# A change to a kernel

A Trainium2 kernel in raw Bass. Each change is traced through the code before it is run; then its result is given, and at the end why.

## The inputs

From the reference program:

~~~python
kernel_name = 'mk_seq_preln_d2_jaxref_r8_5db1d4'
~~~

The reference program's inputs, by name, type and shape:

~~~text
L0_attn_x: float32 [4, 512, 256]
L0_attn_Wq: float32 [256, 256]
L0_attn_bq: float32 [256]
L0_attn_Wkv: float32 [32, 256]
L0_attn_bkv: float32 [32]
L0_ffn_gate_w: float32 [2, 256]
L0_ffn_w_gate: float32 [2, 1024, 256]
L0_ffn_w_up: float32 [2, 1024, 256]
L0_ffn_w_down: float32 [2, 256, 1024]
L1_attn_W_xproj: float32 [48, 256]
L1_attn_W_dt: float32 [256, 32]
L1_attn_b_dt: float32 [256]
L1_attn_A_log: float32 [256, 8]
L1_attn_D_param: float32 [256]
L1_ffn_gate_w: float32 [64, 256]
L1_ffn_w_gate: float32 [64, 256, 176]
L1_ffn_w_up: float32 [64, 256, 176]
L1_ffn_w_down: float32 [64, 176, 256]
L1_ffn_sh_gate: float32 [352, 256]
L1_ffn_sh_up: float32 [352, 256]
L1_ffn_sh_down: float32 [256, 352]
~~~

## The kernel

This version passes the check below. Parts that the changes do not touch are left out, as marked.

~~~python
from contextlib import ExitStack
import concourse.bass as bass
from concourse import mybir
F32 = mybir.dt.float32
U32 = mybir.dt.uint32
I32 = mybir.dt.int32
ALU = mybir.AluOpType
ACT = mybir.ActivationFunctionType
AX = mybir.AxisListType.X
P = 128
B, L, D = 4, 512, 256
N = B * L
J = L // P
K = D // P
H, HD = 16, 16
QKV = D + 2 * HD
FF = 1024
HALF = FF // 512
S0 = J + 1
SLOTS = S0 * P
STEPS = S0 * HALF
NS = 8
# ... lines 23 to 29 stand in the diff
RING = 8
RING_IN_BIG = 5
ROW_RING = 8
FSH = 2 * F1
SH_ROWS = [128, 128, FSH - 256]
XW = D + E
ROWS = N + CAP
# ... lines 37 to 44 left out
ZS = len(LOG1P) + 1
# ... lines 46 to 49 left out
class Ring:
    def __init__(self, slots):
        self.slots, self.k, self.wide = slots, 0, False
    def next(self, uses=1):
        k = self.k
        self.free_at = k - (0 if self.wide else 1)
        self.wide = uses > 1
        self.k += uses
        return k % self.slots, k
    def so_far(self):
        return self.k
def wait_from_one(eng, sem, count):
    if not isinstance(count, int) or count > 0:
        eng.wait_ge(sem, count)
def wait_apart(eng, passed, *waits):
    for sem, value in waits:
        wait_from_one(eng, sem, value)
    if any(not isinstance(v, int) for _, v in waits):
        eng.sem_inc(passed, 1)
def build(nc, x, wq_t, bq, wkv_t, bkv, gate0, wg0_t, wu0_t, wd0_t, wx_t, wdt_t, b_dt, a_log, d_par,
          gate1_t, wg1, wu1, wd1, shg_t, shu_t, shd_t, out):
    with ExitStack() as ctx:
        def sb(name, shape, dt=F32):
            return ctx.enter_context(nc.sbuf_tensor(name, shape, dt))
        def ps(name):
            return ctx.enter_context(nc.psum_tensor(name, [P, 512], F32))
        def sem(name):
            return ctx.enter_context(nc.semaphore(name))
        x_res = sb("x_res", [P, B * J, D])
        ident = sb("ident", [P, P])
# ... lines 80 to 91 left out
        dn0 = big[:, 2 * K * 2 * FF:].rearrange("p (e c d) -> p e c d", e=2, c=8)
# ... lines 93 to 103 left out
            gu1.append(area[:, at_gu:at_dn].rearrange("p (a f) -> p a f", a=4))
            dn1.append(area[0:FC, at_dn:at_dn + 4 * D].rearrange("p (a d) -> p a d", a=4))
        w_x = sb("w_x", [P, K, R + 2 * NS])
# ... lines 107 to 113 stand in the diff
        ln_st = [sb(f"ln_st{i}", [P, J, 6]) for i in range(4)]
        ln_mv = [sb(f"ln_mv{i}", [P, J, 2]) for i in range(4)]
        ln_w = [sb(f"ln_w{i}", [P, 3, J]) for i in range(4)]
# ... lines 117 to 123 left out
        h0_t = act_buf[:, 1024:2048].rearrange("p (s f) -> p s f", s=2)
# ... lines 125 to 132 left out
        xs = in_front["xs"].rearrange("p (s d) -> p s d", s=S0)
        sig = sb("sig", [P, 2, 512])
        xf = sb("xf", [P, J, XW])
        back_t = sb("back_t", [P, K, J, P])
        y_fm = back_t[:].rearrange("p k j t -> p k (j t)")
        x_dbl = sb("x_dbl", [R + 2 * NS, L])
        bc = sb("bc", [P, 2 * NS, L])
        sp_z = sb("sp_z", [P, K, L])
# ... lines 141 to 153 stand in the diff
        top = sb("top", [P, J, 8])
# ... lines 155 to 162 stand in the diff
        at = [0]
        def carve(n):
            at[0] += n
            return area[:, at[0] - n:at[0]]
# ... lines 167 to 171 left out
        h1_t = carve(4 * P)[0:FC, :].rearrange("p (s c t) -> p s c t", s=2, c=2)
        yo = carve(2 * D).rearrange("p (s d) -> p s d", s=2)
        clear = carve(XW)
# ... lines 175 to 183 stand in the diff
        table = nc.dram_tensor("table", (ROWS, XW), F32).ap()
        odd_out = nc.dram_tensor("odd_out", (ROWS, D), F32).ap()
        x_loaded = [sem(f"x_loaded{b}") for b in range(B)]
        w_attn_loaded = sem("w_attn_loaded")
        w_ffn_loaded = sem("w_ffn_loaded")
        w_ssm_loaded = sem("w_ssm_loaded")
# ... lines 190 to 194 left out
        turn_filled = sem("turn_filled")
        turn_moved = sem("turn_moved")
        misc_filled = sem("misc_filled")
# ... lines 198 to 207 stand in the diff
        route_steps = sem("route_steps")
        route_exp = sem("route_exp")
        rows_sorted = sem("rows_sorted")
# ... lines 211 to 215 left out
        bc_stored = sem("bc_stored")
        bc_loaded = sem("bc_loaded")
        z_ready = sem("z_ready")
# ... lines 219 to 231 stand in the diff
        scores_copied = sem("scores_copied")
        top_steps = sem("top_steps")
        round_steps = sem("round_steps")
        table_stored = sem("table_stored")
        out_stored = sem("out_stored")
# ... lines 237 to 251 left out
        passed = {e: sem(f"passed_{e}") for e in ("sp", "pool", "pe", "dve")}
        order = [("F", "ffn_in"), ("B", "ssm_in"), ("R", "rounds", 0), ("A", "attn_in"), ("B", "ssm_proj"),
# ... lines 254 to 259 left out
                 ("F", "ffn", 7), ("A", "route_slots"), ("B", "ssm", 6),
                 ("F", "ffn", 8), ("B", "ssm", 7), ("F", "ffn", 9),
                 ("B", "ssm_skip"), ("R", "rounds", 1), ("B", "ssm_out"), ("F", "ffn_tail"), ("B", "gates_in"),
                 ("R", "rounds", 2), ("B", "gates"), ("B", "places"), ("B", "shared", 0), ("L", "rounds", 0),
                 ("F", "ffn_out"), ("A", "ffn_load"), ("B", "shared", 1), ("L", "rounds", 1), ("L", "rounds", 2),
                 ("L", "tables"), ("B", "shared", 2), ("N", "ssm_norm"), ("B", "shared_out")]
        order = [(*stage, 0)[0:3] for stage in order]
# ... lines 267 to 274 stand in the diff
        def run(eng, stages, skips=()):
            def turn_of(batch, sides):
                for side, name, s in order:
                    if side not in sides:
                        continue
                    for ring, uses, mine in skips:
                        if name not in mine and in_stage(uses, name, s):
                            ring.next(uses[name])
                    if name in stages:
                        stages[name](batch + AHEAD[side], s)
            batches = {"A": range(B), "F": range(B), "B": range(B), "R": range(B - 1), "L": [B - 1],
                       "N": range(B)}
            for turn_no in range(-2, B):
                turn_of(turn_no, [side for side in AHEAD if turn_no + AHEAD[side] in batches[side]])
# ... lines 289 to 299 left out
        def _(sp):
            _, misc, _, _ = rings()
            def row(v, n):
                return v.rearrange("(o n) -> o n", o=1).broadcast_to([P, n])
            xv = x.rearrange("(t p) d -> p t d", p=P)
            sp.dma_start(x_res[:, 0:J, :], xv[:, 0:J, :]).then_inc(x_loaded[0], 16)
            sp.dma_start(w_qkv[:, :, 0:D], wq_t.rearrange("(k p) n -> p k n", p=P)).then_inc(w_attn_loaded, 16)
            sp.dma_start(w_qkv[:, :, D:QKV], wkv_t.rearrange("(k p) n -> p k n", p=P)).then_inc(w_attn_loaded, 16)
            sp.dma_start(b_qkv[:, 0:D], row(bq, D)).then_inc(w_attn_loaded, 16)
            sp.dma_start(b_qkv[:, D:QKV], row(bkv, 2 * HD)).then_inc(w_attn_loaded, 16)
            sp.dma_start(g0_row[:].rearrange("p e d -> p (e d)"),
                         row(gate0.rearrange("e d -> (e d)"), 2 * D)).then_inc(w_attn_loaded, 16)
            for e in range(2):
# ... lines 313 to 315 left out
                sp.dma_start(dn0[:, e, :, :], wd0_t[e].rearrange("(c p) d -> p c d", p=P)).then_inc(w_ffn_loaded, 16)
            for b in range(1, B):
                sp.dma_start(x_res[:, b * J:(b + 1) * J, :], xv[:, b * J:(b + 1) * J, :]).then_inc(x_loaded[b], 16)
            sp.dma_start(a_col[:], a_log.rearrange("(k p) n -> p k n", p=P)).then_inc(w_ssm_loaded, 16)
# ... lines 320 to 326 stand in the diff
            sp.dma_start(w_shd[:, 0:2, :], shd_t[0:256, :].rearrange("(c p) d -> p c d", p=P)).then_inc(w_tail_loaded, 16)
            sp.dma_start(w_shd[0:SH_ROWS[2], 2, :], shd_t[256:FSH, :]).then_inc(w_tail_loaded, 16)
            def ffn_load(b, _):
                wait_apart(sp, passed["sp"], (rows_sorted, (b + 1) * 16 * J))
# ... lines 331 to 337 stand in the diff
                _, use = misc.next(1 + K)
                wait_apart(sp, passed["sp"], (misc_moved, use + 1))
                sp.dma_start(bc_dram, x_dbl[R:R + 2 * NS, :]).then_inc(bc_stored, 16)
                wait_apart(sp, passed["sp"], (bc_stored, (b + 1) * 16))
                wait_apart(sp, passed["sp"], (hc_ready, b * GROUPS))
                sp.dma_start(bc[:].rearrange("p n l -> p (n l)"),
                             bc_dram.rearrange("(o n) l -> o (n l)", o=1).broadcast_to([P, 2 * NS * L])
                             ).then_inc(bc_loaded, 16)
            def places(b, _):
                wait_apart(sp, passed["sp"], (scores_copied, b + 1))
                sp.dma_start(table[0:N, :].rearrange("(b j p) d -> p b j d", b=B, p=P)[:, b, :, :],
                             xf[:]).then_inc(table_stored, 16)
            def shared_out(b, _):
                _, use = misc.next(2)
                wait_apart(sp, passed["sp"], (misc_moved, use + 2))
                sp.dma_start(out[0:N, :].rearrange("(b j p) d -> p b j d", b=B, p=P)[:, b, :, :],
# ... lines 354 to 360 stand in the diff
                    wait_apart(sp, passed["sp"], (down1_filled, p - RING + 1))
                for g, w in ((0, wg1), (1, wu1)):
                    sp.dma_start(gu1[q % RING][:, :, g * F1:(g + 1) * F1],
# ... lines 364 to 371 left out
            run(sp, dict(ffn_load=ffn_load, ffn_out=ffn_out, ssm_proj=ssm_proj, places=places, shared_out=shared_out,
                         weights_ahead=weights_ahead),
                [(misc, MISCS, ("ssm_proj", "shared_out"))])
# ... lines 375 to 377 left out
            sp.wait_ge(out_stored, 16 * B)
            for added in rows_added:
                sp.wait_ge(added, 16 * PAIRS)
# ... lines 381 to 387 stand in the diff
            pool.wait_ge(pool_consts, 3)
            nc.gpsimd.affine_select(out=ident[:], in_=ident[:], compare_op=ALU.not_equal, fill=1.0, base=0,
# ... lines 390 to 392 left out
            for dst, pattern, base, mult in ((tok_local[:], [[P, J]], 0, 1),
# ... lines 394 to 399 left out
            pool.dma_start(sorted_dram.rearrange("(s p) d -> p s d", p=P),
                           clear[:, 0:D].unsqueeze(1).broadcast_to([P, S0, D])).then_inc(scratch_clear, 16)
            pool.dma_start(table[N:ROWS, :], clear[0:CAP, :]).then_inc(scratch_clear, 16)
            pool.dma_start(out[N:ROWS, :], clear[0:CAP, 0:D]).then_inc(scratch_clear, 16)
# ... lines 404 to 409 left out
            def route_slots(b, _):
                wait_apart(pool, passed["pool"], (ln_steps[1], (b + 1) * LN), (route_steps, (b + 1) * RT),
                           (sorted_loaded, b * 16))
                for j in range(J):
                    pool.indirect_dma_start(sorted_dram, bass.IndirectOffsetOnAxis(slot_new[:, j:j + 1], 0),
                                            xn_f[:, j, :], None).then_inc(rows_sorted, 16)
            def ffn_out(b, _):
                wait_apart(pool, passed["pool"], (slot_kept, (b + 1) * 2), (ys_stored, (b + 1) * 16))
# ... lines 418 to 449 stand in the diff
            def fetch(p):
                pool.indirect_dma_start(xg[p % ROW_RING], None, table,
                                        bass.IndirectOffsetOnAxis(idx_get[:, p:p + 1], 0)
                                        ).then_inc(xg_loaded[p % ROW_RING], 16)
            def tables(b, _):
                pool.wait_ge(ids_steps, 6)
# ... lines 456 to 463 stand in the diff
                for e in range(2):
                    wait_from_one(pool, rows_added[e], 16 * p)
                    pool.indirect_dma_start((out, odd_out)[e],
                                            bass.IndirectOffsetOnAxis(idx_add[:, 2 * p + e:2 * p + e + 1], 0),
                                            yo[e * CAP:(e + 1) * CAP, p % 2, :], None, compute_op=ALU.add
# ... lines 469 to 477 left out
        def _(pe):
            turn, misc, gu, _ = rings()
            expert_of, gu_use, h_use = {}, {}, {}
            def transposes(blocks, *ready):
                slot, use = turn.next()
                wait_apart(pe, passed["pe"], (turn_moved, use - 1), *ready)
                for col, rows, width, src in blocks:
                    mm = pe.transpose(turn_ps[slot][0:width, col:col + rows], src, ident[0:rows, 0:rows])
                mm.then_inc(turn_filled, 1)
            def turn_tiles(src, tiles):
# ... lines 488 to 490 left out
                pe.wait_ge(turn_moved, turn.so_far())
            def attn_turn(b, _):
# ... lines 493 to 497 left out
            def attn_qkv(b, _):
                for j in range(J):
                    _, use = misc.next()
                    wait_from_one(pe, misc_moved, use)
                    for k in range(K):
                        mm = pe.matmul(misc_ps[:, 0:QKV], xn_attn_t[:, k, j, :], w_qkv[:, k, :],
                                       start=(k == 0), stop=(k == K - 1))
                    mm.then_inc(misc_filled, 1)
            def route_slots(b, _):
                pe.wait_ge(route_steps, b * RT + RT_SEL)
                _, use = misc.next()
                wait_from_one(pe, misc_moved, use)
                pe.matmul(misc_ps[:, 0:J], before_me[:], rt[:, 6, 0:J], start=True, stop=True)
                pe.matmul(misc_ps[:, J:2 * J], ones[:], rt[:, 6, 0:J], start=True, stop=True).then_inc(misc_filled, 1)
            def ffn_in(b, _):
                if b == 0:
                    pe.wait_ge(w_ffn_loaded, 16 * 6)
                wait_apart(pe, passed["pe"], (route_steps, (b + 1) * RT))
# ... lines 516 to 519 left out
            def gate_up(b, s):
                j, half = s // HALF, s % HALF
                slot, use = gu.next()
                gu_use[s] = use
                wait_from_one(pe, gu_used, gu.free_at)
                for g, bank in ((0, gate_ps[slot]), (1, up_ps[slot])):
                    for k in range(K):
                        mm = pe.matmul(bank[:], xs_t[:, k, j, :],
                                       gu0[:, expert_of[j], k, g, half * 512:(half + 1) * 512],
                                       start=(k == 0), stop=(k == K - 1))
                mm.then_inc(gu_filled, 1)
            def turn_h(b, s):
# ... lines 532 to 558 stand in the diff
                turn_tiles(xf, J)
            def ssm_proj(b, _):
                _, use = misc.next()
                pe.wait_ge(misc_moved, use)
                for k in range(K):
                    mm = pe.matmul(misc_ps[0:R + 2 * NS, :], w_x[:, k, :], y_fm[:, k, :],
                                   start=(k == 0), stop=(k == K - 1))
                mm.then_inc(misc_filled, 1)
                for c in range(K):
                    _, use = misc.next()
# ... lines 569 to 576 stand in the diff
            def gates_in(b, _):
                pe.wait_ge(w_tail_loaded, 16 * 5)
                pe.wait_ge(ln_steps[3], (b + 1) * LN)
                turn_tiles(xf, J)
            def gates(b, _):
                _, use = misc.next()
                pe.wait_ge(misc_moved, use)
                for j in range(J):
                    for k in range(K):
                        mm = pe.matmul(misc_ps[:, j * E:(j + 1) * E], back_t[:, k, j, :], w_g1[:, k, :],
                                       start=(k == 0), stop=(k == K - 1))
                mm.then_inc(misc_filled, 1)
            def places(b, _):
                transposes([(j * P, P, E, marked[:, j, 0:E]) for j in range(J)], (top_steps, (b + 1) * TOP))
            def shared(b, m):
                rows = SH_ROWS[m]
                slot, use = gu.next(2 if m == 2 else 1)
                pe.wait_ge(gu_used, gu.free_at)
                for g, bank in ((0, gate_ps[slot]), (1, up_ps[slot])):
                    for k in range(K):
                        mm = pe.matmul(bank[0:rows, :], w_sh[:, k, g, m * P:m * P + rows], y_fm[:, k, :],
                                       start=(k == 0), stop=(k == K - 1))
                    if g == 1 or m == 2:
                        mm.then_inc(gu_filled, 1)
            def shared_out(b, _):
                pe.wait_ge(gu_used, gu.so_far())
                for j0 in range(0, J, 2):
                    _, use = misc.next()
                    pe.wait_ge(misc_moved, use)
                    for jj in range(2):
                        for m, rows in enumerate(SH_ROWS):
                            mm = pe.matmul(misc_ps[:, jj * D:(jj + 1) * D],
                                           hsh_t[0:rows, m, (j0 + jj) * P:(j0 + jj + 1) * P],
                                           w_shd[0:rows, m, :], start=(m == 0), stop=(m == 2))
                    mm.then_inc(misc_filled, 1)
            def tables(b, _):
                pe.wait_ge(ids_steps, 3)
# ... lines 614 to 621 stand in the diff
                for k in range(K):
                    mm = pe.transpose(turn_ps[0][:, k * P:(k + 1) * P], xg[slot][:, k * P:(k + 1) * P], ident[:])
                mm.then_inc(xg_turned, 1)
            def gate_up1(p, q, i):
# ... lines 626 to 628 left out
                for k in range(K):
                    for e in range(2):
                        mm = pe.matmul(gate_ps[q % 2][e * CAP:(e + 1) * CAP, 0:FSH],
                                       xg_t[:, q % 2, k, e * CAP:(e + 1) * CAP], gu1[q % RING][:, e * K + k, :],
                                       start=(k == 0), stop=(k == K - 1))
                mm.then_inc(gu1_filled, 1)
            def turn_h1(p, par):
                pe.wait_ge(h1_ready, p + 1)
                wait_from_one(pe, h1t_ready, p)
                for c in range(2):
                    mm = pe.transpose(turn_ps[1][0:FC, c * P:(c + 1) * P], h1[:, par, c * FC:(c + 1) * FC], ident[:])
                mm.then_inc(h1_turned, 1)
            def down1(p, slot):
# ... lines 642 to 644 left out
                for c in range(2):
                    for e in range(2):
                        mm = pe.matmul(y_ps[par][e * CAP:(e + 1) * CAP, 0:D],
                                       h1_t[:, par, c, e * CAP:(e + 1) * CAP], dn1[slot % RING][:, e * 2 + c, :],
                                       start=(c == 0), stop=(c == 1))
                mm.then_inc(down1_filled, 1)
# ... lines 651 to 664 left out
        def _(act):
            act.preload_act_table_set("exp_and_others")
            turn, misc, gu, _ = rings()
            def move_turned(out_ap, of_bank):
                slot, use = turn.next()
                act.wait_ge(turn_filled, use + 1)
                nc.scalar.copy(out_ap, of_bank(turn_ps[slot])).then_inc(turn_moved, 1)
# ... lines 672 to 676 left out
            def attn_turn(b, _):
# ... lines 678 to 684 left out
            def ffn_in(b, _):
                move_tiles(xs_t, S0)
            def half_tanh(rows, uses):
                slot, use = gu.next(uses)
                act.wait_ge(gu_filled, use + uses)
                wait_from_one(act, gu_used, gu.free_at)
                nc.scalar.activation(sig[0:rows, slot, :], gate_ps[slot][0:rows, :], ACT.Tanh, scale=0.5
                                     ).then_inc(tanh_ready, 1)
# ... lines 693 to 706 stand in the diff
            def ssm_in(b, _):
                if b == 0:
                    act.wait_ge(w_ssm_loaded, 16 * 5)
                    nc.scalar.activation(a_col[:], a_col[:], ACT.Exp).then_inc(a_ready, 1)
                move_tiles(back_t, J)
            def ssm_proj(b, _):
                _, use = misc.next(1 + K)
                act.wait_ge(misc_filled, use + 1)
                wait_from_one(act, bc_stored, b * 16)
                nc.scalar.copy(x_dbl[:], misc_ps[0:R + 2 * NS, :]).then_inc(misc_moved, 1)
            def ssm_exp(b, _):
                act.wait_ge(z_ready, (b + 1) * K)
                nc.scalar.activation(sp_e, sp_z[:], ACT.Abs).then_inc(sp_funcs, 1)
                act.wait_ge(sp_funcs, b * 2 + 1)
                nc.scalar.activation(sp_e, sp_e, ACT.Exp, scale=-1.0).then_inc(sp_funcs, 1)
            def ssm(b, g):
                c, n0 = g // (NS // GROUP), g % (NS // GROUP) * GROUP
                if n0 == 0:
                    act.wait_ge(z_steps, (b * K + c + 1) * ZS)
# ... lines 726 to 739 stand in the diff
                _, use = misc.next()
                act.wait_ge(misc_moved, use + 1)
                nc.scalar.activation(sc[:], sc[:], ACT.Exp).then_inc(gate_exp, 1)
            def places(b, _):
                wait_from_one(act, round_steps, b * RD)
                act.wait_ge(dve_consts, 4)
                move_turned(work[:, CAP:CAP + L], lambda bank: bank[0:E, :])
            def shared(b, m):
                half_tanh(SH_ROWS[m], 2 if m == 2 else 1)
            def tables(b, _):
# ... lines 750 to 758 stand in the diff
                               ).then_inc(xgt_ready, 1)
            def move_h1(p, par):
                act.wait_ge(h1_turned, p + 1)
                nc.scalar.copy(h1_t[:, par, :, :], turn_ps[1][0:FC, 0:2 * P].rearrange("p (c t) -> p c t", c=2)
# ... lines 763 to 776 left out
        def _(dve):
            turn, misc, gu, silu_ring = rings()
            tt, ts, stt = nc.vector.tensor_tensor, nc.vector.tensor_scalar, nc.vector.scalar_tensor_tensor
# ... lines 780 to 782 left out
            def norm(n, b, dst):
                s, w, mv = ln_steps[n], ln_w[n], ln_mv[n]
                for j in range(J):
                    nc.vector.bn_stats(ln_st[n][:, j, :], x_res[:, b * J + j, :]).then_inc(s, 1)
                wait_apart(dve, passed["dve"], (s, b * LN + J))
# ... lines 788 to 790 left out
                ts(w[:, 0, :], mv[:, :, 1], EPS, None, ALU.add).then_inc(s, 1)
                dve.wait_ge(s, b * LN + 2 * J + 1)
                v, t, r = (w[:, row, :] for row in range(3))
                ts(t.bitcast(I32), v.bitcast(I32), 1, None, ALU.logical_shift_right).then_inc(s, 1)
                dve.wait_ge(s, b * LN + 2 * J + 2)
                ts(r.bitcast(I32), t.bitcast(I32), -1.0, float(HALF_EXPONENT), ALU.mult, ALU.add).then_inc(s, 1)
                for step in range(NEWTON):
                    dve.wait_ge(s, b * LN + 2 * J + 3 + 3 * step)
                    tt(t, r, r, ALU.mult).then_inc(s, 1)
                    dve.wait_ge(s, b * LN + 2 * J + 4 + 3 * step)
                    stt(out=t, in0=t, scalar=-0.5, in1=v, op0=ALU.mult, op1=ALU.mult).then_inc(s, 1)
                    dve.wait_ge(s, b * LN + 2 * J + 5 + 3 * step)
                    stt(out=r, in0=t, scalar=1.5, in1=r, op0=ALU.add, op1=ALU.mult).then_inc(s, 1)
# ... lines 804 to 816 left out
            def attn_qkv(b, _):
# ... lines 818 to 839 left out
            def attn_add(b, _):
# ... lines 841 to 851 left out
                xb = x_res[:, bass.ds(b * J, J), :]
# ... lines 853 to 870 left out
            def route_slots(b, _):
# ... lines 872 to 881 left out
                dve.wait_ge(misc_filled, use + 1)
                nc.vector.tensor_copy(rt[:, 7, :], misc_ps[:, 0:2 * J]).then_inc(misc_moved, 1)
                dve.wait_ge(misc_moved, use + 1)
                nc.vector.tensor_tensor_scan(rt[:, 8, 0:J], ones[:, 0:J], rt[:, 7, J:2 * J], 0.0,
                                             ALU.mult, ALU.add).then_inc(s, 1)
                tt(rt[:, 9, 0:J], rt[:, 7, 0:J], rt[:, 7, J:2 * J], ALU.subtract).then_inc(s, 1)
                tt(rt[:, 10, 0:J], rt[:, 6, 0:J], last_slot[:], ALU.mult).then_inc(s, 1)
                dve.wait_ge(s, b * RT + 18)
                tt(rt[:, 11, 0:J], rt[:, 9, 0:J], rt[:, 8, 0:J], ALU.add).then_inc(s, 1)
                dve.wait_ge(s, b * RT + 19)
                tt(rt[:, 12, 0:J], tok_local[:], rt[:, 11, 0:J], ALU.subtract).then_inc(s, 1)
                dve.wait_ge(s, b * RT + 20)
                tt(slot_new[:], rt[:, 12, 0:J], rt[:, 10, 0:J], ALU.add).then_inc(s, 1)
                ts(rt_ex[:], tile_thr[:], rt[0:1, 8, J - 1:J], None, ALU.is_le).then_inc(s, 1)
            def silu(rows, dst, uses):
                slot, use = gu.next(uses)
# ... lines 898 to 904 left out
                for u in range(0, 512, w):
                    stt(out=dst[:, u:u + w], in0=s[:, u:u + w], scalar=0.5, in1=up_ps[slot][0:rows, u:u + w],
                        op0=ALU.mult, op1=ALU.mult).then_inc(gu_used, 1)
            def ffn_in(b, _):
# ... lines 909 to 912 left out
            def ffn(b, s):
                silu(P, h0[:, s % 2, :], 1)
            def ffn_out(b, _):
                dve.wait_ge(yt_loaded, (b + 1) * 16 * J)
                dve.wait_ge(slot_kept, (b + 1) * 2)
                for j in range(J):
                    xt = x_res[:, b * J + j, :]
                    stt(out=xt, in0=xs[:, j, :], scalar=slot_w[:, j:j + 1], in1=xt,
                        op0=ALU.mult, op1=ALU.add).then_inc(x_after_ffn, 1)
                wait_apart(dve, passed["dve"], (x_after_ffn, (b + 1) * J))
            def ssm_norm(b, _):
                wait_apart(dve, passed["dve"], (table_stored, b * 16))
                norm(2, b, xf)
# ... lines 926 to 931 stand in the diff
                    _, use = misc.next()
                    dve.wait_ge(misc_filled, use + 1)
                    ts(sp_z[:, c, :], misc_ps[:], bdt_col[:, c:c + 1], None, ALU.add).then_inc(misc_moved, 1)
                dve.wait_ge(misc_moved, use + 1)
                dve.sem_inc(z_ready, K)
            def ssm_delta(b, c):
                s, done = z_steps, (b * K + c) * ZS
                e, d = sp_e[:, c, :], delta[:, c, :]
                dve.wait_ge(sp_funcs, b * 2 + 2)
                ts(d, e, LOG1P[-1], None, ALU.mult).then_inc(s, 1)
                for k in range(len(LOG1P) - 2, -1, -1):
                    dve.wait_ge(s, done + len(LOG1P) - 1 - k)
                    stt(out=d, in0=d, scalar=LOG1P[k], in1=e, op0=ALU.add, op1=ALU.mult).then_inc(s, 1)
# ... lines 945 to 983 stand in the diff
                _, use = misc.next()
                s = gate_steps
                dve.wait_ge(misc_filled, use + 1)
                lg = misc_ps[:, 0:J * E].rearrange("p (j e) -> p j e", j=J)
                reduce(sc_s[:, 0, :], lg, AX, ALU.max).then_inc(s, 1)
                dve.wait_ge(s, b * GT + 1)
                tt(sc[:], lg, wide(sc_s[:, 0, :], E), ALU.subtract).then_inc(misc_moved, 1)
                dve.wait_ge(gate_exp, b + 1)
                reduce(sc_s[:, 1, :], sc[:], AX, ALU.add).then_inc(s, 1)
# ... lines 993 to 996 left out
                tt(sc66[:, :, 0:E], sc[:], wide(sc_s[:, 2, :], E), ALU.mult).then_inc(s, 1)
                wait_apart(dve, passed["dve"], (s, (b + 1) * GT))
            def places(b, _):
# ... lines 1000 to 1007 left out
                wait_apart(dve, passed["dve"], (s, b * TOP + J + 2))
# ... lines 1009 to 1012 left out
                stt(out=marked[:, :, 0:E], in0=marked[:, :, 0:E], scalar=-3.0,
                    in1=wide(tok_value[:, bass.ds(b * J, J)], E), op0=ALU.is_equal, op1=ALU.mult).then_inc(s, 1)
            values_turned = {}
            def rounds(b, m):
                s = round_steps
                if m == 0:
                    dve.wait_ge(turn_moved, values_turned[b])
# ... lines 1020 to 1026 left out
                if last == ROUNDS:
                    nc.vector.tensor_copy(work[:, 0:CAP], keep[:]).then_inc(s, 1)
                    dve.wait_ge(s, (b + 1) * RD)
            def shared(b, m):
                silu(SH_ROWS[m], hsh_t[0:SH_ROWS[m], m, :], 2 if m == 2 else 1)
            def shared_out(b, _):
                for j0 in range(0, J, 2):
                    _, use = misc.next()
                    dve.wait_ge(misc_filled, use + 1)
                    tt(o_sb[:, j0:j0 + 2, :], x_res[:, bass.ds(b * J + j0, 2), :],
                       misc_ps[:].rearrange("p (j d) -> p j d", j=2), ALU.add).then_inc(misc_moved, 1)
# ... lines 1038 to 1041 left out
            def tables(b, _):
# ... lines 1043 to 1048 left out
                turn.next()
                dve.wait_ge(turn_moved, turn.so_far())
                by_pair = ids_t.rearrange("p (n e) -> p n e", e=2)
                for e in range(2):
                    rows = slice(e * CAP, (e + 1) * CAP)
                    nc.vector.tensor_copy(idx_get[rows, :], by_pair[rows, :, e]).then_inc(ids_steps, 1)
# ... lines 1055 to 1064 stand in the diff
                for added in rows_added:
                    wait_from_one(dve, added, 16 * (p - 1))
                for e in range(2):
                    rows = slice(e * CAP, (e + 1) * CAP)
                    col = D + e + 2 * p
                    ts(yo[rows, par, :], y_ps[par][rows, 0:D], xg[slot][rows, bass.ds(col, 1)], None,
                       ALU.mult).then_inc(yo_halves, 1)
# ... lines 1072 to 1085 left out
def kernel(**inputs):
# ... lines 1087 to 1089 left out
    def arr(name, *axes):
        a = np.asarray(inputs[name])
        return np.ascontiguousarray(a.transpose(axes) if axes else a)
    arrays = {
        "x": arr("L0_attn_x").reshape(N, D),
        "wq_t": arr("L0_attn_Wq", 1, 0), "bq": arr("L0_attn_bq"),
        "wkv_t": arr("L0_attn_Wkv", 1, 0), "bkv": arr("L0_attn_bkv"),
        "gate0": arr("L0_ffn_gate_w"),
# ... lines 1098 to 1104 stand in the diff
        "shd_t": arr("L1_ffn_sh_down", 1, 0),
    }
    nc = bacc.Bacc("TRN2", target_bir_lowering=False, num_devices=1)
# ... lines 1108 to 1113 left out
~~~

## The check

Each version is built for the chip and then run in the instruction-level simulator with its race detector on. The run must end, and the outputs must be finite and agree with the reference within bounds. A version can fail by a data race, a semaphore race, a deadlock, NaN or inf, wrong values, a read of memory that it has not written, or a refusal by the build. The simulator fills memory that was never written with NaN and refuses most reads of bytes that still belong to an earlier tile.

## Change 1, to the kernel above

~~~diff
--- before.py
+++ after.py
@@ -23,7 +23,8 @@
 R = D // 8
 GROUP = 2
 GROUPS = K * NS // GROUP
-C_ON_VECTOR = (B - 2, B - 1)
+PER_CHUNK = GROUPS // K
+HS_RING = 3
 E, CAP, TOPK, F1 = 64, 64, 6, 176
 FC = F1 // 2
 PAIRS = E // 2
@@ -107,7 +108,8 @@
         w_dt = sb("w_dt", [R, D])
         bdt_col = sb("bdt_col", [P, K])
         a_col = sb("a_col", [P, K, NS])
-        d_row = sb("d_row", [P, D])
+        d_col = sb("d_col", [P, K])
+        d_diag = sb("d_diag", [P, K, P])
         w_g1 = sb("w_g1", [P, K, E])
         w_sh = sb("w_sh", [P, K, 2, FSH])
         w_shd = sb("w_shd", [P, 3, D])
@@ -141,13 +143,11 @@
         hsh_t = sb("hsh_t", [P, 3, L])
         sp_e = hsh_t[:, 0:K, :]
         io_buf = sb("io_buf", [P, J * D])
-        y_tok = io_buf[:].rearrange("p (j d) -> p j d", j=J)
-        o_sb = y_tok
-        q_buf = y_tok
+        o_sb = io_buf[:].rearrange("p (j d) -> p j d", j=J)
+        q_buf = o_sb
         delta = sb("delta", [P, K, L])
         d_a = sb("d_a", [P, 2, GROUP, L])
-        hs = sb("hs", [P, 2, GROUP, L])
-        y_half = sb("y_half", [P, L])
+        hs = sb("hs", [P, HS_RING, GROUP, L])
         sc = sb("sc", [P, J, E])
         sc66 = sb("sc66", [P, J, E + 2])
         sc_s = sb("sc_s", [P, 3, J])
@@ -155,8 +155,8 @@
         marked = sb("marked", [P, J, E + 2])
         work = sb("work", [CAP, CAP + L])
         keep = sb("keep", [CAP, CAP])
-        ids = sb("ids", [CAP, 2, CAP])
-        ids_z = sb("ids_z", [CAP, CAP])
+        ids = sp_z[0:CAP, 0, 0:2 * CAP].rearrange("e (a s) -> e a s", a=2)
+        ids_z = sp_z[0:CAP, 1, 0:CAP]
         idx_get = sb("idx_get", [P, PAIRS], U32)
         idx_add = sb("idx_add", [CAP, E], U32)
         area = bc[:].rearrange("p n l -> p (n l)")
@@ -175,9 +175,9 @@
         gate_ps = [ps("gate_ps0"), ps("gate_ps1")]
         up_ps = [ps("up_ps0"), ps("up_ps1")]
         turn_ps = [ps("turn_ps0"), ps("turn_ps1")]
-        down_ps = ps("down_ps")
+        ssm_ps = ps("ssm_ps")
         misc_ps = ps("misc_ps")
-        y_ps = [down_ps, misc_ps]
+        y_ps = [ssm_ps, misc_ps]
         sorted_dram = nc.dram_tensor("sorted_dram", (SLOTS, D), F32).ap()
         ysorted_dram = nc.dram_tensor("ysorted_dram", (SLOTS, D), F32).ap()
         bc_dram = nc.dram_tensor("bc_dram", (2 * NS, L), F32).ap()
@@ -198,10 +198,9 @@
         misc_moved = sem("misc_moved")
         gu_filled = sem("gu_filled")
         gu_used = sem("gu_used")
-        down_filled = sem("down_filled")
-        down_moved = sem("down_moved")
         tanh_ready = sem("tanh_ready")
         silu_steps = sem("silu_steps")
+        y_copied = sem("y_copied")
         ln_steps = [sem(f"ln_steps{i}") for i in range(4)]
         attn_steps = sem("attn_steps")
         attn_exp = sem("attn_exp")
@@ -219,13 +218,13 @@
         z_steps = sem("z_steps")
         sp_funcs = sem("sp_funcs")
         du_ready = sem("du_ready")
-        skip_steps = sem("skip_steps")
+        diag_ready = sem("diag_ready")
         da_ready = sem("da_ready")
         dbu_ready = sem("dbu_ready")
         scanned = sem("scanned")
         hc_ready = sem("hc_ready")
-        sum_steps = sem("sum_steps")
         group_summed = sem("group_summed")
+        y_moved = sem("y_moved")
         x_after_ssm = sem("x_after_ssm")
         gate_steps = sem("gate_steps")
         gate_exp = sem("gate_exp")
@@ -267,8 +266,10 @@
         AHEAD = {"A": 2, "F": 1, "B": 0, "R": -1, "L": 0, "N": 1}
         TURNS = dict(attn_turn=2, ffn_in=3, ffn=1, ffn_tail=1, ssm_in=2, ssm_out=2, gates_in=2, places=1,
                      tables=1)
-        MISCS = dict(attn_qkv=J, route_slots=1, ssm_proj=1 + K, gates=1, shared_out=2)
+        MISCS = dict(attn_qkv=J, route_slots=1, ssm_proj=1 + K, gates=1, shared_out=2, ffn=1, ffn_tail=1)
         def in_stage(uses, name, s):
+            if uses is MISCS and name == "ffn":
+                return 1 if s >= 3 and s % HALF == 1 else 0
             return 0 if name == "ffn" and s == 0 else uses.get(name, 0)
         def rings():
             return Ring(2), Ring(1), Ring(2), Ring(1)
@@ -320,7 +321,7 @@
             sp.dma_start(w_x[:], wx_t.rearrange("(k p) n -> p k n", p=P)).then_inc(w_ssm_loaded, 16)
             sp.dma_start(w_dt[:], wdt_t).then_inc(w_ssm_loaded, 16)
             sp.dma_start(bdt_col[:], b_dt).then_inc(w_ssm_loaded, 16)
-            sp.dma_start(d_row[:], row(d_par, D)).then_inc(w_ssm_loaded, 16)
+            sp.dma_start(d_col[:], d_par).then_inc(w_ssm_loaded, 16)
             sp.dma_start(w_g1[:], gate1_t.rearrange("(k p) n -> p k n", p=P)).then_inc(w_tail_loaded, 16)
             for g, w in ((0, shg_t), (1, shu_t)):
                 sp.dma_start(w_sh[:, :, g, :], w.rearrange("(k p) f -> p k f", p=P)).then_inc(w_tail_loaded, 16)
@@ -331,7 +332,7 @@
                 wait_apart(sp, passed["sp"], (x_after_ffn, b * J))
                 sp.dma_start(xs, sorted_dram.rearrange("(s p) d -> p s d", p=P)).then_inc(sorted_loaded, 16)
             def ffn_out(b, _):
-                wait_apart(sp, passed["sp"], (down_moved, (b + 1) * S0))
+                wait_apart(sp, passed["sp"], (y_copied, (b + 1) * S0))
                 wait_apart(sp, passed["sp"], (yt_loaded, b * 16 * J))
                 sp.dma_start(ysorted_dram.rearrange("(s p) d -> p s d", p=P), xs).then_inc(ys_stored, 16)
             def ssm_proj(b, _):
@@ -354,7 +355,7 @@
                              o_sb).then_inc(out_stored, 16)
             def weights(p, q, i):
                 if isinstance(p, int) and p < RING_IN_BIG:
-                    sp.wait_ge(down_filled, B * S0)
+                    sp.wait_ge(y_copied, B * S0)
                 elif isinstance(p, int) and p < RING:
                     sp.wait_ge(x_after_ffn, B * J)
                 else:
@@ -381,7 +382,6 @@
             sp.wait_ge(sums_added, 16)
         @block.gpsimd
         def _(pool):
-            tt = nc.gpsimd.tensor_tensor
             nc.gpsimd.memset(clear, 0.0).then_inc(pool_consts, 1)
             nc.gpsimd.memset(ones[:], 1.0).then_inc(pool_consts, 1)
             nc.gpsimd.memset(ident[:], 0.0).then_inc(pool_consts, 1)
@@ -418,32 +418,6 @@
                 for j in range(J):
                     pool.indirect_dma_start(xs[:, j, :], None, ysorted_dram,
                                             bass.IndirectOffsetOnAxis(slot_idx[:, j:j + 1], 0)).then_inc(yt_loaded, 16)
-            def ssm_delta(b, c):
-                pool.wait_ge(z_steps, (b * K + c + 1) * ZS)
-                tt(sp_z[:, c, :], delta[:, c, :], y_fm[:, c, :], ALU.mult).then_inc(du_ready, 1)
-                if c == 0:
-                    pool.wait_ge(bc_loaded, (b + 1) * 16)
-                    delta_b(b, 0)
-            def ssm_skip(b, _):
-                xn = xf[:, :, 0:D]
-                tt(xn, xn, d_row[:].unsqueeze(1).broadcast_to([P, J, D]), ALU.mult).then_inc(skip_steps, 1)
-                pool.wait_ge(skip_steps, b * 2 + 1)
-                xb = x_res[:, bass.ds(b * J, J), :]
-                tt(xb, xb, xn, ALU.add).then_inc(skip_steps, 1)
-            def delta_b(b, g):
-                c, n0 = g // (NS // GROUP), g % (NS // GROUP) * GROUP
-                wait_from_one(pool, group_summed, b * GROUPS + max(g - 1, 0))
-                pool.wait_ge(du_ready, b * K + c + 1)
-                tt(hs[:, g % 2, :, :], sp_z[:, c, :].unsqueeze(1).broadcast_to([P, GROUP, L]), bc[:, n0:n0 + GROUP, :],
-                   ALU.mult).then_inc(dbu_ready, 1)
-            def ssm(b, g):
-                if g + 1 < GROUPS:
-                    delta_b(b, g + 1)
-                if b not in C_ON_VECTOR:
-                    pool.wait_ge(scanned, b * GROUPS + g + 1)
-                    n0 = NS + g % (NS // GROUP) * GROUP
-                    tt(hs[:, g % 2, :, :], hs[:, g % 2, :, :], bc[:, n0:n0 + GROUP, :], ALU.mult
-                       ).then_inc(hc_ready, 1)
             def gates(b, _):
                 wait_apart(pool, passed["pool"], (gate_steps, (b + 1) * GT))
                 nc.gpsimd.tensor_copy(xf[:, :, D:XW], sc66[:, :, 0:E]).then_inc(scores_copied, 1)
@@ -456,8 +430,7 @@
                 pool.wait_ge(table_stored, 16 * B)
                 for p in range(ROW_RING):
                     fetch(p)
-            run(pool, dict(route_slots=route_slots, ffn_out=ffn_out, ssm_delta=ssm_delta, ssm=ssm, ssm_skip=ssm_skip, gates=gates,
-                           tables=tables))
+            run(pool, dict(route_slots=route_slots, ffn_out=ffn_out, gates=gates, tables=tables))
             pool.wait_ge(out_stored, 16 * B)
             for p in range(PAIRS):
                 pool.wait_ge(yo_halves, 2 * (p + 1))
@@ -532,27 +505,25 @@
                 pe.wait_ge(gu_used, gu_use[s] + 1)
                 h_use[s] = turn.so_far()
                 transposes([(c * P, P, P, h0[:, s % 2, c * P:(c + 1) * P]) for c in range(4)])
-            def down(b, s):
-                j, half = s // HALF, s % HALF
-                pe.wait_ge(turn_moved, h_use[s] + 1)
-                if half == 0:
-                    wait_from_one(pe, down_moved, b * S0 + j)
-                for c in range(4):
-                    mm = pe.matmul(down_ps[:, 0:D], h0_t[:, s % 2, c * P:(c + 1) * P],
-                                   dn0[:, expert_of[j], half * 4 + c, :],
-                                   start=(half == 0 and c == 0), stop=(half == 1 and c == 3))
-                if half == 1:
-                    mm.then_inc(down_filled, 1)
+            def down(b, j):
+                _, use = misc.next()
+                pe.wait_ge(turn_moved, h_use[j * HALF + HALF - 1] + 1)
+                wait_apart(pe, passed["pe"], (misc_moved, use))
+                for half in range(HALF):
+                    for c in range(4):
+                        mm = pe.matmul(misc_ps[:, 0:D], h0_t[:, half, c * P:(c + 1) * P],
+                                       dn0[:, expert_of[j], half * 4 + c, :],
+                                       start=(half == 0 and c == 0), stop=(half == HALF - 1 and c == 3))
+                mm.then_inc(misc_filled, 1)
             def ffn(b, s):
                 gate_up(b, s)
+                if s >= 3 and s % HALF == 1:
+                    down(b, s // HALF - 1)
                 if s >= 1:
                     turn_h(b, s - 1)
-                if s >= 2:
-                    down(b, s - 2)
             def ffn_tail(b, _):
                 turn_h(b, STEPS - 1)
-                down(b, STEPS - 2)
-                down(b, STEPS - 1)
+                down(b, S0 - 1)
             def ssm_in(b, _):
                 pe.wait_ge(w_ssm_loaded, 16 * 5)
                 pe.wait_ge(ln_steps[2], (b + 1) * LN)
@@ -569,8 +540,25 @@
                     pe.wait_ge(misc_moved, use)
                     pe.matmul(misc_ps[:], w_dt[:, c * P:(c + 1) * P], x_dbl[0:R, :], start=True, stop=True
                               ).then_inc(misc_filled, 1)
+            def sum_states(b, g):
+                c = g // PER_CHUNK
+                if b == 0 and g == 0:
+                    pe.wait_ge(diag_ready, K)
+                if g % PER_CHUNK == 0:
+                    wait_from_one(pe, y_moved, b * K + c)
+                    pe.matmul(ssm_ps[:], d_diag[:, c, :], y_fm[:, c, :], start=True, stop=False)
+                pe.wait_ge(hc_ready, b * GROUPS + g + 1)
+                for n in range(GROUP):
+                    mm = pe.matmul(ssm_ps[:], ident[:], hs[:, g % HS_RING, n, :], start=False,
+                                   stop=(g % PER_CHUNK == PER_CHUNK - 1 and n == GROUP - 1))
+                mm.then_inc(group_summed, 1)
+            def ssm(b, g):
+                if g >= 1:
+                    sum_states(b, g - 1)
+            def ssm_skip(b, _):
+                sum_states(b, GROUPS - 1)
             def ssm_out(b, _):
-                pe.wait_ge(group_summed, (b + 1) * GROUPS)
+                pe.wait_ge(y_moved, (b + 1) * K)
                 for j0 in range(0, J, 2):
                     transposes([((jj * K + c) * P, P, P, y_fm[:, c, (j0 + jj) * P:(j0 + jj + 1) * P])
                                 for jj in range(2) for c in range(K)])
@@ -614,8 +602,8 @@
                 transposes([(0, CAP, P, ids[:].rearrange("e a s -> e (a s)"))])
                 pe.wait_ge(turn_moved, turn.so_far())
             run(pe, dict(attn_turn=attn_turn, attn_qkv=attn_qkv, route_slots=route_slots, ffn_in=ffn_in, ffn=ffn,
-                         ffn_tail=ffn_tail, ssm_in=ssm_in, ssm_proj=ssm_proj, ssm_out=ssm_out, gates_in=gates_in,
-                         gates=gates, places=places, shared=shared, shared_out=shared_out, tables=tables))
+                         ffn_tail=ffn_tail, ssm_in=ssm_in, ssm_proj=ssm_proj, ssm=ssm, ssm_skip=ssm_skip,
+                         ssm_out=ssm_out, gates_in=gates_in, gates=gates, places=places, shared=shared, shared_out=shared_out, tables=tables))
             def turn_rows(p, slot, count):
                 pe.wait_ge(xg_loaded[slot], 16 * count)
                 wait_from_one(pe, xgt_ready, p)
@@ -693,14 +681,17 @@
             def move_h(s):
                 move_turned(h0_t[:, s % 2, :], lambda bank: bank[:])
             def move_y(b, j):
-                act.wait_ge(down_filled, b * S0 + j + 1)
-                nc.scalar.copy(xs[:, j, :], down_ps[:, 0:D]).then_inc(down_moved, 1)
+                _, use = misc.next()
+                act.wait_ge(misc_filled, use + 1)
+                nc.scalar.copy(xs[:, j, :], misc_ps[:, 0:D]).then_inc(misc_moved, 1)
+                act.wait_ge(misc_moved, use + 1)
+                act.sem_inc(y_copied, 1)
             def ffn(b, s):
                 half_tanh(P, 1)
+                if s >= 3 and s % HALF == 1:
+                    move_y(b, s // HALF - 1)
                 if s >= 1:
                     move_h(s - 1)
-                if s >= 3 and (s - 2) % HALF == 1:
-                    move_y(b, (s - 2) // HALF)
             def ffn_tail(b, _):
                 move_h(STEPS - 1)
                 move_y(b, S0 - 1)
@@ -726,14 +717,17 @@
                 if g == 0:
                     act.wait_ge(a_ready, 2)
                     act.wait_ge(dve_consts, 1)
+                if g == PER_CHUNK + 1:
+                    move_sum(b, 0)
                 wait_from_one(act, scanned, b * GROUPS + max(g - 1, 0))
                 for n in range(GROUP):
                     nc.scalar.activation(d_a[:, g % 2, n, 1:L], delta[:, c, 1:L], ACT.Exp,
                                          scale=a_col[:, c, n0 + n:n0 + n + 1]).then_inc(da_ready, 1)
-            def ssm_out(b, _):
-                wait_from_one(act, out_stored, b * 16)
-                for j0 in range(0, J, 2):
-                    move_turned(y_tok[:, j0:j0 + 2, :], lambda bank: bank[:].rearrange("p (j d) -> p j d", j=2))
+            def move_sum(b, c):
+                act.wait_ge(group_summed, b * GROUPS + (c + 1) * PER_CHUNK)
+                nc.scalar.copy(y_fm[:, c, :], ssm_ps[:]).then_inc(y_moved, 1)
+            def ssm_skip(b, _):
+                move_sum(b, K - 1)
             def gates_in(b, _):
                 move_tiles(back_t, J)
             def gates(b, _):
@@ -750,9 +744,9 @@
                 move_turned(ids_t, lambda bank: bank[:, 0:E])
             run(act, dict(attn_turn=attn_turn, attn_score=attn_score, route_gate=route_gate, ffn_in=ffn_in, ffn=ffn,
                           ffn_tail=ffn_tail, ssm_in=ssm_in, ssm_proj=ssm_proj, ssm_exp=ssm_exp, ssm=ssm,
-                          ssm_out=ssm_out, gates_in=gates_in, gates=gates, places=places, shared=shared,
+                          ssm_skip=ssm_skip, gates_in=gates_in, gates=gates, places=places, shared=shared,
                           tables=tables),
-                [(misc, MISCS, ("ssm_proj", "gates"))])
+                [(misc, MISCS, ("ssm_proj", "gates", "ffn", "ffn_tail")), (turn, TURNS, ("attn_turn", "ffn_in", "ffn", "ffn_tail", "ssm_in", "gates_in", "places", "tables"))])
             def move_rows(p, par):
                 act.wait_ge(xg_turned, p + 1)
                 nc.scalar.copy(xg_t[:, par, :, :], turn_ps[0][:, 0:K * P].rearrange("p (k t) -> p k t", k=K)
@@ -926,6 +920,8 @@
             def ssm_proj(b, _):
                 if b == 0:
                     dve.wait_ge(a_ready, 1)
+                    for c in range(K):
+                        ts(d_diag[:, c, :], ident[:], d_col[:, c:c + 1], None, ALU.mult).then_inc(diag_ready, 1)
                     ts(a_col[:], a_col[:], -1.0, None, ALU.mult).then_inc(a_ready, 1)
                 misc.next()
                 for c in range(K):
@@ -945,39 +941,32 @@
                 dve.wait_ge(s, done + len(LOG1P))
                 stt(out=d, in0=sp_z[:, c, :], scalar=0.0, in1=d, op0=ALU.max, op1=ALU.add).then_inc(s, 1)
             def ssm(b, g):
+                c, n0 = g // PER_CHUNK, g % PER_CHUNK * GROUP
                 flat = "p n l -> p (n l)"
-                buf = hs[:, g % 2, :, :]
-                dve.wait_ge(da_ready, b * GROUPS * GROUP + GROUP * g + GROUP)
-                dve.wait_ge(dbu_ready, b * GROUPS + g + 1)
+                buf, at = hs[:, g % HS_RING, :, :], b * GROUPS + g
+                if g == 0:
+                    dve.wait_ge(bc_loaded, (b + 1) * 16)
+                if n0 == 0:
+                    dve.wait_ge(z_steps, (b * K + c + 1) * ZS)
+                    tt(sp_z[:, c, :], delta[:, c, :], y_fm[:, c, :], ALU.mult).then_inc(du_ready, 1)
+                    dve.wait_ge(du_ready, b * K + c + 1)
+                wait_from_one(dve, group_summed, at - HS_RING + 1)
+                tt(buf, sp_z[:, c, :].unsqueeze(1).broadcast_to([P, GROUP, L]), bc[:, n0:n0 + GROUP, :], ALU.mult
+                   ).then_inc(dbu_ready, 1)
+                dve.wait_ge(da_ready, at * GROUP + GROUP)
+                dve.wait_ge(dbu_ready, at + 1)
                 nc.vector.tensor_tensor_scan(buf.rearrange(flat), d_a[:, g % 2, :, :].rearrange(flat),
                                              buf.rearrange(flat), 0.0, ALU.mult, ALU.add).then_inc(scanned, 1)
-                if b in C_ON_VECTOR:
-                    n0 = NS + g % (NS // GROUP) * GROUP
-                    dve.wait_ge(scanned, b * GROUPS + g + 1)
-                    tt(buf, buf, bc[:, n0:n0 + GROUP, :], ALU.mult).then_inc(hc_ready, 1)
-                    add_up(b, g)
-                elif g >= 1:
-                    add_up(b, g - 1)
-            def add_up(b, g):
-                c, quarter = g // (NS // GROUP), g % (NS // GROUP)
-                dve.wait_ge(hc_ready, b * GROUPS + g + 1)
-                if quarter == 0:
-                    tt(y_fm[:, c, :], hs[:, g % 2, 0, :], hs[:, g % 2, 1, :], ALU.add).then_inc(group_summed, 1)
-                else:
-                    dve.wait_ge(group_summed, b * GROUPS + g)
-                    tt(y_half[:], hs[:, g % 2, 0, :], hs[:, g % 2, 1, :], ALU.add).then_inc(sum_steps, 1)
-                    dve.wait_ge(sum_steps, b * (GROUPS - K) + g - c)
-                    tt(y_fm[:, c, :], y_fm[:, c, :], y_half[:], ALU.add).then_inc(group_summed, 1)
-            def ssm_skip(b, _):
-                if b not in C_ON_VECTOR:
-                    add_up(b, GROUPS - 1)
+                dve.wait_ge(scanned, at + 1)
+                tt(buf, buf, bc[:, NS + n0:NS + n0 + GROUP, :], ALU.mult).then_inc(hc_ready, 1)
             def ssm_out(b, _):
-                _, use = turn.next(2)
-                dve.wait_ge(turn_moved, use + 2)
-                dve.wait_ge(skip_steps, (b + 1) * 2)
-                xb = x_res[:, bass.ds(b * J, J), :]
-                tt(xb, xb, y_tok, ALU.add).then_inc(x_after_ssm, 1)
-                wait_apart(dve, passed["dve"], (x_after_ssm, b + 1))
+                for j0 in range(0, J, 2):
+                    slot, use = turn.next()
+                    dve.wait_ge(turn_filled, use + 1)
+                    xb = x_res[:, bass.ds(b * J + j0, 2), :]
+                    tt(xb, xb, turn_ps[slot][:].rearrange("p (j d) -> p j d", j=2), ALU.add).then_inc(x_after_ssm, 1)
+                wait_apart(dve, passed["dve"], (x_after_ssm, (b + 1) * (J // 2)))
+                dve.sem_inc(turn_moved, J // 2)
             def gates_in(b, _):
                 norm(3, b, xf)
             def gates(b, _):
@@ -1055,10 +1044,11 @@
                 nc.vector.tensor_copy(idx_add[:], ids_t[0:CAP, :]).then_inc(ids_steps, 1)
             run(dve, dict(attn_in=attn_in, attn_qkv=attn_qkv, attn_score=attn_score, attn_add=attn_add,
                           route_gate=route_gate, route_slots=route_slots, ffn_in=ffn_in, ffn=ffn, ffn_out=ffn_out,
-                          ssm_norm=ssm_norm, ssm_proj=ssm_proj, ssm_delta=ssm_delta, ssm=ssm, ssm_skip=ssm_skip,
+                          ssm_norm=ssm_norm, ssm_proj=ssm_proj, ssm_delta=ssm_delta, ssm=ssm,
                           ssm_out=ssm_out, gates_in=gates_in, gates=gates, places=places, shared=shared,
                           shared_out=shared_out, rounds=rounds, tables=tables),
-                [(turn, TURNS, ("ssm_out", "tables"))])
+                [(turn, TURNS, ("ssm_out", "tables")),
+                 (misc, MISCS, ("attn_qkv", "route_slots", "ssm_proj", "gates", "shared_out"))])
             def weigh(p, slot):
                 par = slot % 2
                 dve.wait_ge(down1_filled, p + 1)
@@ -1098,7 +1088,7 @@
         "wg0_t": arr("L0_ffn_w_gate", 0, 2, 1), "wu0_t": arr("L0_ffn_w_up", 0, 2, 1),
         "wd0_t": arr("L0_ffn_w_down", 0, 2, 1),
         "wx_t": arr("L1_attn_W_xproj", 1, 0), "wdt_t": arr("L1_attn_W_dt", 1, 0),
-        "b_dt": np.ascontiguousarray(arr("L1_attn_b_dt").reshape(K, P).T), "a_log": arr("L1_attn_A_log"), "d_par": arr("L1_attn_D_param"),
+        "b_dt": np.ascontiguousarray(arr("L1_attn_b_dt").reshape(K, P).T), "a_log": arr("L1_attn_A_log"), "d_par": np.ascontiguousarray(arr("L1_attn_D_param").reshape(K, P).T),
         "gate1_t": arr("L1_ffn_gate_w", 1, 0),
         "wg1": arr("L1_ffn_w_gate"), "wu1": arr("L1_ffn_w_up"), "wd1": arr("L1_ffn_w_down"),
         "shg_t": arr("L1_ffn_sh_gate", 1, 0), "shu_t": arr("L1_ffn_sh_up", 1, 0),
~~~

### Trace

1. Inventory, in diff order.
- Constants: `C_ON_VECTOR` goes; `PER_CHUNK` = 8 // 2 = 4, `HS_RING` = 3.
- `d_row` becomes `d_col` [P,2] and `d_diag` [P,2,128]; `y_tok` and `y_half` go; `o_sb` and `q_buf` share `io_buf`; `hs` has 3 slots; `ids`, `ids_z` become views of `sp_z`.
- PSUM: `down_ps` becomes `ssm_ps`; expert down products go to `misc_ps`.
- Semaphores: `down_*`, `skip_steps`, `sum_steps` go; `y_copied`, `diag_ready`, `y_moved` come.
- `MISCS` gains `ffn`, `ffn_tail`.
- SP: `d_col` load and `y_copied` waits. Pool: all scan work removed.
- PE: `down(b, j)`, `sum_states`. ACT: `move_y`, `move_sum`, `ssm_out` removed. DVE: diagonals, products, scan, `ssm_out` from PSUM. Host: `d_par` reshaped.

2. Space. `hs` grows 4096 bytes per partition; `y_half` frees 2048, `ids` 512, `ids_z` 256; `d_row` 1024 is exchanged for `d_diag` 1024 plus 8. Net growth is 1288 bytes. The total cannot be formed from the printed lines. PSUM stays at eight banks: 2 + 2 + 2 + 1 + 1.

3. `d_col` and `d_diag`. The count on `w_ssm_loaded` is still five DMAs, 80. ACT waits for 80 before `a_ready` 1; DVE waits for `a_ready` 1 and then scales `ident` by `d_col[:, c]`. `ident` comes from Pool; DVE has consumed PE results built from transposes with `ident` by then. PE waits for `diag_ready` 2. The host shape [P, K] matches, as for `b_dt`. The product `d_diag.T @ y_fm` is the skip term.

4. Does the misc numbering agree over engines? `in_stage` gives one use at ffn s = 3, 5, 7, 9 and one in the tail: five, equal to S0. PE calls `down` for j = 0, 1, 2, 3, then 4. ACT owns `ffn` and `ffn_tail` and in them calls `misc.next()` only in `move_y`, at the same s. SP and DVE skip them through the lists. Each move needs `misc_filled` use + 1, and PE fills only after `misc_moved` reaches use, so the alternating incrementers are serialized.

5. `h0_t` in `down`. At s = 3, j = 0: h of s = 0 and 1 sit in slots 0 and 1; the wait is for `h_use[1] + 1`. Slot 0 is rewritten by `move_h(2)`, which waits for transposes issued after these matmuls; the Trainium skill's tensor-engine page says MATMULs complete in program order. The last trip: `turn_h(9)`, wait for its move, `down(4)`. Both close. `y_copied` rises only after ACT waits for its own copy, so SP's waits of 5 per batch hold.

6. `ssm_ps`. For c = 0, PE waits `y_moved` 2b, then starts with the diagonal over the whole bank; groups 0 to 3 accumulate. ACT moves chunk 0 at g = 5 after `group_summed` 8b + 4, whose matmuls PE issued in stage 4. PE in stage 5 waits for `y_moved` 2b + 1, which that copy supplies. Chunk 1 ends in `ssm_skip`. No cycle. The overwrite of `y_fm[:, c]` follows the PE and DVE reads through `hc_ready` and `group_summed`.

7. Is the three-slot `hs` freed at a batch boundary? Within a batch g = 3 waits for 1, so group 0 is summed. At b = 1, g = 0, `at` = 8 and the wait is for 6, yet slot 0 was last used by g = 6, needing 7. The local wait is short by one. DVE's `ssm_out(0)` had however waited for `turn_filled` from transposes behind `y_moved` 2, behind `group_summed` 8. That closes it.

8. `turn_moved` now has two incrementers. With the uses of `ssm_out` u and u+1, PE waits for u before the second fill. So ACT has reached u before DVE can add 2. ACT's next move needs the tail's fill, which waits for u+1. ACT skips two uses in `ssm_out`; DVE takes the two slots in order. DVE adds to `turn_moved` only after `x_after_ssm` 2(b+1), so both reads are complete. Closed.

9. `ids` in `sp_z`: the last `sp_z` reads are DVE products that DVE waited for through `dbu_ready`; ACT's Abs is behind `sp_funcs`. `tables` runs after all scans of batch 3. Views stay contiguous over 128 elements.

10. Waits that left with removed blocks. ACT's `ssm_out` held `wait_from_one(act, out_stored, b * 16)`. It protected `io_buf`: the SP store of `o_sb` for batch b-1 had to finish before batch b wrote the buffer, and DVE inherited this through `turn_moved`. Who protects `o_sb` now? DVE's `shared_out` opens with `for j0 in range(0, J, 2)`, waits for `misc_filled` and writes `o_sb[:, j0:j0 + 2, :]`. No `out_stored` wait stands before the write.

11. Could `attn_qkv`, which writes `q_buf` in the same bytes, supply the order? Its lines are left out. Even with such a wait, side A runs for turn + 2 in 0 to 3, so its last trip is turn 1. Turn 2 runs B batch 2 and turn 3 runs B batch 3 with no A stage. In turn 2 the batch 1 store must be complete at `out_stored` 32; in turn 3, 48.

12. Could other DVE waits imply it? PE's `shared_out` waits for `gu_used` and `misc_moved`, neither tied to the store. SP only issues the store and goes on. `ssm_norm(3)` waits for `table_stored` 48, a later DMA on the SP queue, and `ssm(2, 0)` waits for `bc_loaded`, also a later one. The Trainium skill's DMA page states that completion is not FIFO per issuing engine, so neither says that the earlier store has finished reading `io_buf` on all engines. The remaining printed `out_stored` waits stand after the `run` calls of SP and Pool. If the check treats one queue as ordered, these later waits would cover it, which leaves some doubt.

13. Weighing. Numbering, PSUM and `hs` close. The fault found is a DVE write of `o_sb` in turns 2 and 3 unordered with the DMA read of the previous batch. The forecast is a data race, with a pass possible if an unprinted line or queue ordering covers it.

Verdict before the run: it fails with a data race (chance of passing: 42 in 100).

### Result

The version passed the check. It also gave the right result on a Trainium2 chip.

## Why change 1 passed

A near version failed with a semaphore race:

~~~text
SemaphoreRace: Activation (I-5010) increments semaphore 113:turn_moved from 35 to 36 and is not ordered after DVE (I-6265)'s wait for it >= 35, which can be met by DVE (I-6263) (incremented it to 35) and also by this update: on hardware the wait may pass after either.
~~~

From that version to this one:

~~~diff
--- before.py
+++ after.py
@@ -948,4 +948,5 @@
                     dve.wait_ge(bc_loaded, (b + 1) * 16)
                 if n0 == 0:
+                    dve.wait_ge(z_steps, (b * K + c + 1) * ZS)
                     tt(sp_z[:, c, :], delta[:, c, :], y_fm[:, c, :], ALU.mult).then_inc(du_ready, 1)
                     dve.wait_ge(du_ready, b * K + c + 1)
@@ -964,7 +965,7 @@
                     dve.wait_ge(turn_filled, use + 1)
                     xb = x_res[:, bass.ds(b * J + j0, 2), :]
-                    tt(xb, xb, turn_ps[slot][:].rearrange("p (j d) -> p j d", j=2), ALU.add).then_inc(turn_moved, 1)
-                dve.wait_ge(turn_moved, use + 1)
-                dve.sem_inc(x_after_ssm, 1)
+                    tt(xb, xb, turn_ps[slot][:].rearrange("p (j d) -> p j d", j=2), ALU.add).then_inc(x_after_ssm, 1)
+                wait_apart(dve, passed["dve"], (x_after_ssm, (b + 1) * (J // 2)))
+                dve.sem_inc(turn_moved, J // 2)
             def gates_in(b, _):
                 norm(3, b, xf)
~~~

The easiest break is `turn_moved`, which ACT and DVE both increment. `transposes` waits only for `use - 1`, since there are two banks.

By the printed use counts, 33 uses precede `ssm_out` of batch 0, which takes uses 33 and 34. The next is the `ffn_tail` transpose, use 35, which needs `turn_moved` >= 34.

In the near version DVE increments once per add. Its first add gives 34 and releases PE, so ACT's tail copy (likely I-5010) may increment while DVE's second add is pending. DVE's `dve.wait_ge(turn_moved, use + 1)`, >= 35, can then be met by ACT's increment instead of I-6263's. An increment that the wait did not count, but that can meet it in place of a counted one, is a race when it is ordered neither after the wait nor after all the increments that the wait counted, and ACT's increment is ordered after neither.

Here the adds raise `x_after_ssm`, which only DVE increments, and DVE waits on that. Then `dve.sem_inc(turn_moved, J // 2)` moves 33 to 35 at once. PE cannot pass 34 earlier, ACT cannot join in, and DVE has no wait on `turn_moved` there.

The `o_sb` reuse is likely covered by the added `dve.wait_ge(bc_loaded, (b + 1) * 16)`: that load follows the previous output store on SP. How the checker orders the pair is not shown.

The trace in hindsight. Step 12 went wrong. It named `bc_loaded`, then held that "completion is not FIFO per issuing engine" leaves the store uncovered. The DMA page's counterexample is a later DMA on fewer engines. It also says that each engine's semaphore increment lands only after every earlier write from that engine, across its queues.

The number of engines was not checked. The `out` store and the `bc` load both have a slowest dimension of 128 partitions, so by that page's rule each uses all 16. Within one ring a later packet's write comes after an earlier packet's read, so a full `bc_loaded` then implies that the previous store has read `io_buf`. `ssm_proj` for batch b follows `shared_out` for b-1 on SP, so DVE's wait in `ssm` protects the `o_sb` write in every later batch. Step 13's race falls with this.

Step 8 reached the right lines and correct counts, but closed on completed reads. It did not state that no DVE wait on `turn_moved` remains there.

To carry over. When a second engine starts to increment a shared counter, check at each wait which increments can meet it, given how early the two-bank ring releases the next fill. Before calling a removed DMA wait missing, compare the engine counts of the store and of the later DMA that is waited for.
